# A change to a kernel

A Trainium2 kernel in raw Bass. Each change is traced through the code before it is run; then its result is given, and at the end why.

## The inputs

The reference program's inputs, by name, type and shape:

~~~text
x: float32 [32, 64, 128]
ctx_1024: float32 [32, 64, 128]
mask_BxS2_bf1: bool [32, 64]
L0_xattn_sa_wq: float32 [128, 1024]
L0_xattn_sa_bq: float32 [1024]
L0_xattn_sa_wk: float32 [128, 1024]
L0_xattn_sa_bk: float32 [1024]
L0_xattn_sa_wv: float32 [128, 1024]
L0_xattn_sa_bv: float32 [1024]
L0_xattn_sa_wo: float32 [1024, 128]
L0_xattn_sa_bo: float32 [128]
L0_xattn_ca_wq: float32 [128, 1024]
L0_xattn_ca_bq: float32 [1024]
L0_xattn_ca_wk: float32 [128, 1024]
L0_xattn_ca_bk: float32 [1024]
L0_xattn_ca_wv: float32 [128, 1024]
L0_xattn_ca_bv: float32 [1024]
L0_xattn_ca_wo: float32 [1024, 128]
L0_xattn_ca_bo: float32 [128]
L0_xattn_ffn_w1: float32 [128, 512]
L0_xattn_ffn_b1: float32 [512]
L0_xattn_ffn_w2: float32 [512, 128]
L0_xattn_ffn_b2: float32 [128]
L0_xattn_ln1_g: float32 [128]
L0_xattn_ln1_b: float32 [128]
L0_xattn_ln2_g: float32 [128]
L0_xattn_ln2_b: float32 [128]
L0_xattn_ln3_g: float32 [128]
L0_xattn_ln3_b: float32 [128]
L1_xattn_Wq: float32 [128, 1024]
L1_xattn_Wk: float32 [128, 1024]
L1_xattn_Wv: float32 [128, 1024]
L1_xattn_Wo: float32 [1024, 128]
L1_xattn_ln_gamma: float32 [128]
L1_xattn_ln_beta: float32 [128]
~~~

## The kernel

This version passes the check below. Parts that the changes do not touch are left out, as marked.

~~~python
from contextlib import ExitStack
import numpy as np
import concourse.bass as bass
from concourse import mybir
ALU = mybir.AluOpType
ACT = mybir.ActivationFunctionType
F32 = mybir.dt.float32
F32R = mybir.dt.float32r
BF16 = mybir.dt.bfloat16
AX_X = mybir.AxisListType.X
B, S, E = 32, 64, 128
H, D = 16, 64
PAIRS = H // 2
UNITS = B // 2
CU = 2
CT = CU * 128
LAYERS = 3
N = LAYERS * UNITS
FFN = 512
FC = FFN // 128
HALF = PAIRS // 2
NEG = -1.0e30
BANKS = 4
FIRST, END = -2, N + 2
def projected(u):
    g = u // 2 + 1
    return g if g < N // 2 else None
def ffn_chunk(u):
    g = (u - 5) // 2
    return g if u % 2 and UNITS // 2 <= g < UNITS else None
def attends(u):
    return 0 <= u < N
def turns(u):
    return 0 <= u - 1 < N
def finishes(u):
    return 0 <= u - 2 < N
def rotary(u):
    return projected(u) is not None and projected(u) * 2 // UNITS == 2
def split_heads(u):
    return 2 * UNITS <= u < N
def heads_in_ring(u):
    return finishes(u) and u >= 2 * UNITS
def turned_in(u):
    return projected(u + 1) if u % 2 else projected(u)
def turn_in_step(g):
    return 2 * g - 3 if by_head(2 * g - 2) else 2 * g - 2
def by_head(u):
    return attends(u) and rotary(u)
def fills(u):
    heads = [("O", b, "A") for b in range(2)] if heads_in_ring(u) else []
    turn_in = [("T", 0, "AD")] if u % 2 == 0 and projected(u) is not None and not by_head(u) else []
    values = [("V", j, "A") for j in range(2)] if attends(u) else []
    probabilities = [("P", j, "A") for j in range(2)] if turns(u) else []
    result = [("Y", 0, "D")] if finishes(u) else []
    project = []
    if projected(u) is not None:
        name = "K" if u % 2 else "Q"
        for j in range(4):
            project.append((name + "r", j, "D") if rotary(u) else (name, j, "ADAA"[j]))
    late = u > 0 and u % UNITS == 0
    early, late = ([], values) if late else (values, [])
    next_in = [("T", 0, "AD")] if u % 2 and by_head(u + 1) else []
    if by_head(u):
        ffn = [("FT", 0, "AD")], [("F1", 0, "A"), ("F1", 1, "A")], [("F2", 0, "D")]
        into, inside, outof = ffn if ffn_chunk(u) is not None else ([], [], [])
        return project[:2] + heads + project[2:] + into + values + inside + result + probabilities + outof + next_in
    if ffn_chunk(u) is not None:
        k = len(project) // 2
        return heads + early[:1] + [("FT", 0, "AD")] + early[1:] + probabilities + project[:2] + [("F1", 0, "A")] \
            + project[2:k] + [("F1", 1, "D")] + project[k:] + [("F2", 0, "D")] + result + late + next_in
    if u % 2:
        return heads + early + probabilities + project + result
    k = len(project) // 2
    return heads + turn_in + early + probabilities + project[:k] + result + project[k:] + late
class Tally:
    def __init__(self, events):
        self.events = {u: [tuple(e) for e in events(u)] for u in range(FIRST, END)}
    def before(self, u):
        return sum(len(self.events[v]) for v in range(FIRST, u))
    def at(self, u, *event):
        return self.before(u) + self.events[u].index(event) + 1
FILL = Tally(lambda u: [(n, j) for n, j, _ in fills(u)])
EMPTY_A = Tally(lambda u: [(n, j) for n, j, who in fills(u) if "A" in who])
EMPTY_D = Tally(lambda u: [(n, j) for n, j, who in fills(u) if "D" in who])
ALL_FILLS = [(u, n, j, who) for u in range(FIRST, END) for n, j, who in fills(u)]
SCORED = Tally(lambda u: [()] if attends(u) else [])
SHIFTED = Tally(lambda u: [(0,), (1,)] if attends(u) and not by_head(u) else [])
EXPED = Tally(lambda u: [(0,), (1,)] if attends(u) else [])
NORMED = Tally(lambda u: [(0,), (1,)] if attends(u) else [])
WEIGHTED = Tally(lambda u: [()] if finishes(u) and not heads_in_ring(u) else [])
HEADED = Tally(lambda u: [(0,), (1,)] if finishes(u) and not heads_in_ring(u) else [])
def by_vector(u):
    return u == END - 1
def vector_steps(u):
    softmax = [("sum",), ("recip",)] + ([] if split_heads(u) else [("rinv",)]) if attends(u) else []
    ffn = [("fstat", 0), ("fstat", 1), ("fmv", 0), ("fmv", 1), ("fgain", 0), ("fgain", 1)] if ffn_chunk(u) is not None else []
    ffn_out = [("fout", 0), ("fout", 1)] if ffn_chunk(u - 1) is not None else []
    result = [("stat",), ("mv",)] if finishes(u) else []
    quick = [("gain",), ("out",)] if by_vector(u) else []
    maxima = ([("max", 0)] if split_heads(u) else [("max", 0), ("max", 1)]) if attends(u) else []
    if by_head(u):
        return maxima + ([] if split_heads(u) else [("eighth",)]) + result + ffn + ffn_out + softmax
    return maxima + softmax + ffn + result + ffn_out + quick
VSTEP = Tally(vector_steps)
LN_STEPS = ["eps", "rstd", "mr", "scaled", "norm", "gain"]
def residual_steps(u):
    return [("rbias",), ("rbo",), ("res",)] if finishes(u) and u - 2 < 2 * UNITS else []
PSTEP = Tally(lambda u: residual_steps(u)
              + ([("fres",)] if ffn_chunk(u) is not None else [])
              + ([(n, 0) for n in (LN_STEPS[:2] if by_vector(u) else LN_STEPS + ["out"])] if finishes(u) else [])
              + ([("feps",), ("frstd",)] if ffn_chunk(u) is not None else []))
ROTATED = Tally(lambda u: [(n, j) for n, j, _ in fills(u) if n[1:] == "r"])
def vector_order(u):
    emptied = [("empty", at) for at, (_, _, who) in enumerate(fills(u)) if "D" in who]
    if not attends(u):
        return (emptied[:1] + [("weights", 0), ("weights", 1)] + emptied[1:]) if u < 0 else emptied
    before = [("norm", u - 1, 0), ("norm", u - 1, 1)] if by_head(u - 1) else []
    ffn_out = [("fout", 0)] if ffn_chunk(u - 1) is not None else []
    if by_head(u):
        return [("max", 0)] + ([] if split_heads(u) else [("max", 1)]) + [("weights", 0)] + emptied[:4] + before + emptied[4:] \
            + ffn_out + [("sum", 0)]
    head = [("max", 0)] + ([] if split_heads(u) else [("max", 1)]) + before + [("shift", 0), ("shift", 1), ("weights", 0)]
    n = 1 if u % 2 == 0 and projected(u) is not None or ffn_chunk(u) is not None else 0
    return head + emptied[:n] + [("sum", 0)] + emptied[n:n + 1] + [("norm", u, 0)] + emptied[n + 1:n + 2] \
        + [("norm", u, 1)] + emptied[n + 2:] + ffn_out
def build(nc, a, out):
    ctx = ExitStack()
    with ctx:
        def sb(name, shape, dt=F32):
            return ctx.enter_context(nc.sbuf_tensor(name, shape, dt))
        def psum(name):
            return ctx.enter_context(nc.psum_tensor(name, [128, 512], F32))
        def sem(name):
            return ctx.enter_context(nc.semaphore(name))
        X = sb("X", [128, UNITS, E])
        C = sb("C", [128, UNITS, E])
        xT_hi = sb("xT_hi", [128, 2, CU, 3 * S], F32R)
        xT_lo = sb("xT_lo", [128, 2, CU, 3 * S], F32R)
        cT_hi = sb("cT_hi", [128, UNITS // CU, CU, 3 * S], F32R)
        cT_lo = sb("cT_lo", [128, UNITS // CU, CU, 3 * S], F32R)
        w_raw = [sb(f"w{n}_raw", [128, H * D]) for n in "qkv"]
        w_hi = [sb(f"w{n}_hi", [128, H * D], F32R) for n in "qkv"]
# ... lines 143 to 163 left out
        vv = sb("vv", [128, 2, 2, PAIRS, D])
        probs = sb("probs", [128, 2, H, S])
        probsT = sb("probsT", [128, 2, 512])
        headsT = sb("headsT", [128, PAIRS, 2, S])
# ... lines 168 to 192 left out
        ps_a = ctx.enter_context(nc.psum_tensor("ps_a", [128, 4, 512], F32))
# ... lines 194 to 212 left out
        bvwo_read = sem("bvwo_read")
        filled = sem("filled")
        act_emptied = sem("act_emptied")
        dve_emptied = sem("dve_emptied")
        scored = sem("scored")
        shifted = sem("shifted")
        exped = sem("exped")
        normed = sem("normed")
        weighted = sem("weighted")
        headed = sem("headed")
        dve_step = sem("dve_step")
# ... lines 224 to 229 left out
        def weight(layer, which):
            return a[prefix[layer] + (("w" if layer < 2 else "W") + which)]
        def rows(ap):
            return ap.partition_broadcast(128)
        N_CONST = 2
        EYES, CAUSAL, W1_SPLIT = 4, 7, 9
        READY = 4
        FIRST_MASKED, FIRST_VALID, MASKED, VALID, OTHER_VALID, FOLD = 2, 5, 7, 10, 13, 17
        def parts_ready(layer, n):
            return layer + (2 if n == 0 else 1)
        def new_weights(u, after_input=False):
            if u < 0:
                return {(-2, False): (0, 0), (-2, True): (0, 1), (-1, False): (0, 2)}.get((u, after_input))
            if not after_input and UNITS - 3 <= u <= 2 * UNITS and u % UNITS in (13, 14, 0):
                return (u + 3) // UNITS, {13: 0, 14: 1, 0: 2}[u % UNITS]
            return None
        def inputs_of(g):
            layer, place = g * CU // UNITS, g % (UNITS // CU)
            x = (xT_hi[:, g % 2, :, :], xT_lo[:, g % 2, :, :])
            return x, (cT_hi[:, place, :, :], cT_lo[:, place, :, :]) if layer else x
        def by_unit(columns):
            return columns.rearrange("e (u t) -> e u t", u=CU)
        def turned(j):
            a, b = (turn[:, j % 2, k, :].rearrange("d (h t) -> d h t", h=2) for k in range(2))
            return a, b[:, ::-1, :]
        def ring(u, at):
            return ps_p[(FILL.before(u) + at) % BANKS]
        def head_bank(u, b):
            return ring(u, head_at(u) + b) if heads_in_ring(u) else ps_a[:, 2 + b, :]
        def head_at(u):
            return [n for n, _, _ in fills(u)].index("O")
        @block.sync
        def _(sp):
# ... lines 263 to 282 left out
            sp.dma_start(C[:, :, :], context).then_inc(late_loaded, 16)
            result = out.rearrange("(u b) s e -> (b s) u e", b=2)
            for u in range(1, END + 1):
                if u in (1, UNITS + 1):
# ... lines 287 to 290 left out
                if u == UNITS + 3:
                    sp.wait_ge(filled, FILL.at(UNITS + 1, "Y", 0))
                    sp.dma_start(wo[:, 0, :, :], weight(2, "o").rearrange("(p r) e -> r p e", r=128)).then_inc(wo_loaded, 16)
                done = u - 3
                if 2 * UNITS <= done < N:
# ... lines 296 to 299 left out
                    v = done % 2
                    sp.dma_start(result[:, done % UNITS:done % UNITS + 1, :], y_out[:, v:v + 1, :]).then_inc(stored[v], 16)
            for v in range(2):
                sp.wait_ge(stored[v], 16 * UNITS // 2)
        @block.tensor
        def _(pe):
            mm = nc.tensor.matmul
            def split_product(dst, w, x):
                mm(dst, w[0], x[0], start=True, stop=False)
                mm(dst, w[0], x[1], start=False, stop=False)
                return mm(dst, w[1], x[0], start=False, stop=True)
            def scores(u):
                par, v, layer = u // 2 % 2, u % 2, u // UNITS
                if by_head(u - 1):
                    pe.wait_ge(exped, EXPED.before(u))
                elif SHIFTED.before(u):
                    pe.wait_ge(shifted, SHIFTED.before(u))
                if layer == 2 and v == 0:
                    pe.wait_ge(rotated, ROTATED.before(u))
                elif v == 0:
                    pe.wait_ge(act_emptied, EMPTY_A.at(u - 1, "K", 3))
                    pe.wait_ge(dve_emptied, EMPTY_D.at(u - 1, "K", 1))
                if layer == 2:
                    if u == 2 * UNITS:
                        pe.wait_ge(setup_dve, FOLD)
                        pe.wait_ge(headed, HEADED.before(u))
                    for i in range(4):
                        for b in range(2):
# ... lines 328 to 341 left out
                    return
                for h in range(2):
                    for b in range(2):
                        of = slice(64 * h, 64 * h + 64)
                        m = mask[of, 0 if layer == 0 else 1, u % UNITS, b:b + 1, :]
                        mm(ps_a[64 * b:64 * b + 64, h ^ b, :], eye_bf[of, of], m.broadcast_to([64, 8, S]),
                           start=True, stop=False, skip_group_check=True)
                for p in range(PAIRS):
                    for h in range(2):
                        for b in range(2):
                            t = (2 * v + b) * S
                            of = slice(64 * h, 64 * h + 64)
                            last = mm(ps_a[64 * b:64 * b + 64, h ^ b, 64 * p:64 * p + 64],
                                      qT[of, par, p, t:t + S], kT[of, par, p, t:t + S],
                                      start=False, stop=True, skip_group_check=True)
                last.then_inc(scored, 1)
            def weight_values(u):
                w, last = u - 2, None
                pe.wait_ge(act_emptied, EMPTY_A.at(u - 1, "P", 1))
                if heads_in_ring(u):
                    for b in range(2):
                        bank_free(u, head_at(u) + b)
                for p in range(PAIRS):
                    for g in range(2):
                        for b in range(2):
                            c = g ^ b
                            of = slice(64 * g, 64 * g + 64)
                            q = 128 * (p % HALF) + 64 * b
                            before, last = last, mm(head_bank(u, b)[64 * c:64 * c + 64, 64 * p:64 * p + 64],
                                      vv[of, w % 2, c, p, :], probsT[of, p // HALF, q:q + 64],
                                      start=True, stop=True, skip_group_check=True)
                if heads_in_ring(u):
                    before.then_inc(filled, 1)
                    last.then_inc(filled, 1)
                else:
                    last.then_inc(weighted, 1)
            def bank_free(u, at):
                n = FILL.before(u) + at
                if n >= BANKS:
                    was_u, was_name, was_j, who = ALL_FILLS[n - BANKS]
                    if "A" in who:
                        pe.wait_ge(act_emptied, EMPTY_A.at(was_u, was_name, was_j))
                    if "D" in who:
                        pe.wait_ge(dve_emptied, EMPTY_D.at(was_u, was_name, was_j))
            def fill(u, at, name, j):
                bank = ring(u, at)
                bank_free(u, at)
                if name == "T":
                    g = turned_in(u)
                    layer, first = g * CU // UNITS, g * CU % UNITS
                    if layer == 0:
                        pe.wait_ge([first_x_loaded, second_x_loaded][g] if g < 2 else x_loaded, 16)
                    elif layer == 1:
                        pe.wait_ge(late_loaded, 32)
                        pe.wait_ge(pool_step, PSTEP.at(g * CU + 1 - UNITS + 2, "out", 0))
                    else:
                        pe.wait_ge(dve_step, VSTEP.at(g * CU + 6 - UNITS, "fout", 1))
                    for k in range(CU):
                        last = nc.tensor.transpose(bank[:, 128 * k:128 * k + 128], X[:, first + k, :], eye[:, :])
                    for k in range(CU if layer == 1 else 0):
                        last = nc.tensor.transpose(bank[:, CT + 128 * k:CT + 128 * k + 128], C[:, first + k, :], eye[:, :])
                elif name == "V":
                    if j == 0 and u % UNITS == 0:
                        pe.wait_ge(w_ready[2], parts_ready(u // UNITS, 2))
                    g, layer = u // 2, u // UNITS
                    if layer < 2:
                        pe.wait_ge(repeated, g + 1)
                    x = [s[:, u % 2, S * j:S * j + 2 * S] for s in inputs_of(g)[1]]
                    w = [s[:, :].rearrange("e (p h d) -> e p h d", h=2, d=D)[:, :, j, :] for s in (w_hi[2], w_lo[2])]
                    mm(bank[:, :], x[0], w[0], start=True, stop=False)
                    mm(bank[:, :], x[0], w[1], start=False, stop=False)
                    last = mm(bank[:, :], x[1], w[0], start=False, stop=True)
                elif name == "P":
                    pe.wait_ge(normed, NORMED.at(u - 1, j))
                    for pp in range(HALF):
                        at_head = 2 * (HALF * j + pp)
                        last = nc.tensor.transpose(bank[:, 128 * pp:128 * pp + 128],
                                                   probs[:, (u - 1) % 2, at_head:at_head + 2, :].rearrange("q h k -> q (h k)"),
                                                   eye[:, :])
                elif name[0] in "QK":
                    n_w = "QK".index(name[0])
                    g = projected(u)
                    x = [s[:, :, 0:2 * S] for s in inputs_of(g)[n_w]]
                    if j == 0:
                        pe.wait_ge(act_emptied, EMPTY_A.at(turn_in_step(g), "T", 0))
                        pe.wait_ge(dve_emptied, EMPTY_D.at(turn_in_step(g), "T", 0))
                        if g * CU % UNITS == 0:
                            pe.wait_ge(w_ready[n_w], parts_ready(g * CU // UNITS, n_w) - (1 if name == "Q" and g == 0 else 0))
                    if (name, j, g) == ("Q", 2, 0):
                        pe.wait_ge(w_ready[0], 2)
                    for k in range(2):
                        of = slice(256 * j + k, 256 * j + 256, 2) if name[1:] == "r" else slice(128 * (2 * j + k), 128 * (2 * j + k) + 128)
                        last = split_product(by_unit(bank[:, CT * k:CT * k + CT]),
                                             [s[:, of] for s in (w_hi[n_w], w_lo[n_w])], x)
                elif name == "Y":
                    if heads_in_ring(u):
                        pe.wait_ge(act_emptied, EMPTY_A.at(u, "O", 1))
                    else:
                        pe.wait_ge(headed, HEADED.at(u, 1))
# ... lines 441 to 443 left out
                    for p in range(PAIRS):
                        last = mm(bank[:, 0:E], headsT[:, p, :, :].rearrange("r b q -> r (b q)"), wo[:, layer % 2, p, :],
                                  start=(p == 0), stop=(p == PAIRS - 1))
                elif name == "FT":
                    pe.wait_ge(pool_step, PSTEP.at(u - 2, "out", 0))
                    for v in range(2):
                        k = (u - 5 + v) % 4
                        last = nc.tensor.transpose(bank[:, 128 * v:128 * v + 128], x2[:, k, :], eye[:, :])
                elif name == "F1":
                    if j == 0:
                        pe.wait_ge(setup_pool, W1_SPLIT)
                        pe.wait_ge(act_emptied, EMPTY_A.at(u, "FT", 0))
                        pe.wait_ge(dve_emptied, EMPTY_D.at(u, "FT", 0))
                    for k in range(2):
# ... lines 458 to 461 left out
                else:
                    if by_head(u):
                        pe.wait_ge(act_emptied, EMPTY_A.at(u, "F1", 1))
                    else:
                        pe.wait_ge(act_emptied, EMPTY_A.at(u, "F1", 0))
                        pe.wait_ge(dve_emptied, EMPTY_D.at(u, "F1", 1))
                    for v in range(2):
                        for c in range(FC):
                            last = mm(bank[:, E * v:E * v + E], hT[:, c, 128 * v:128 * v + 128], w2[:, c, :],
                                      start=(c == 0), stop=(c == FC - 1))
                last.then_inc(filled, 1)
            def bias_of_values():
                pe.wait_ge(bv_folded, 2)
                for layer in range(2):
                    last = mm(ps_a[:, 2 + layer, 0:E], ones, turn[:, layer, :, :].rearrange("r h d -> r (h d)")[:, 0:E],
                              start=True, stop=True)
                    last.then_inc(bvwo_done, 1)
            def keep_clock(n):
                for _ in range(n):
                    mm(ps_a[:, 0, 0:128], eye[:, :], eye[:, :], start=True, stop=True)
            pe.wait_ge(setup_pool, EYES)
            keep_clock(2)
            for u in range(FIRST, END):
# ... lines 485 to 488 left out
                if u == 2:
                    pe.wait_ge(bvwo_read, 2)
                if finishes(u) and not heads_in_ring(u):
                    weight_values(u)
                for at, (name, j, _) in enumerate(fills(u)):
                    if (name, j) == ("O", 0):
                        weight_values(u)
                    elif name != "O":
                        fill(u, at, name, j)
                    if u == FIRST and name == "T":
                        keep_clock(4)
                if u == 1:
                    bias_of_values()
        @block.scalar
        def _(act):
            def empty(u, at, name, j):
                bank = ring(u, at)
                act.wait_ge(filled, FILL.before(u) + at + 1)
                if name == "O":
                    ins = nc.scalar.activation(headsT[:, :, j, :], bank[:, :].rearrange("r (p q) -> r p q", q=S), ACT.Copy)
                elif name == "T":
                    g = turned_in(u)
                    for k, (hi, _) in enumerate(inputs_of(g)[:2 if g * CU // UNITS == 1 else 1]):
                        ins = nc.scalar.activation(hi[:, :, 0:2 * S], by_unit(bank[:, CT * k:CT * k + CT]), ACT.Copy)
                elif name == "FT":
                    ins = nc.scalar.activation(x2T_hi[:, :], bank[:, 0:CT], ACT.Copy)
                elif name == "V":
                    ins = nc.scalar.activation(vv[:, u % 2, j, :, :].rearrange("k p d -> k (p d)"), bank[:, :], ACT.Copy)
                elif name == "P":
                    ins = nc.scalar.activation(probsT[:, j, :], bank[:, :], ACT.Copy)
                elif name in ("Q", "K"):
                    g = projected(u)
                    to, bias = (qT, bq) if name == "Q" else (kT, bk)
                    for k in range(2):
                        p = 2 * j + k
                        ins = nc.scalar.activation(to[:, g % 2, p, :], bank[:, CT * k:CT * k + CT], ACT.Identity,
                                                   bias=bias[:, g * CU // UNITS, p:p + 1])
                elif name == "F1":
                    for k in range(2):
                        c = 2 * j + k
                        ins = nc.scalar.activation(hT[:, c, :], bank[:, CT * k:CT * k + CT], ACT.Relu,
                                                   bias=b1[:, c:c + 1])
                ins.then_inc(act_emptied, 1)
            def heads_out(u):
                act.wait_ge(weighted, WEIGHTED.at(u))
                for b in range(2):
                    nc.scalar.activation(headsT[:, :, b, :], head_bank(u, b).rearrange("r (p q) -> r p q", q=S), ACT.Copy)\
                      .then_inc(headed, 1)
            def exponentials(u, j):
                if by_head(u):
                    act.wait_ge(dve_step, VSTEP.at(u, "max", 0) if split_heads(u) else VSTEP.at(u, "eighth"))
                    for n in range(8 * j, 8 * j + 8):
                        if split_heads(u):
                            scale, bank, k = 1.0, n % 4, n // 4
                            at = 4 * bank + k
                        else:
                            scale, bank, k = float(D) ** -0.5, n % 2, n // 2
                            at = PAIRS * bank + k
                        ins = nc.scalar.activation(probs[:, u % 2, n, :], ps_a[:, bank, 64 * k:64 * k + 64], ACT.Exp,
                                                   bias=top[:, at:at + 1], scale=scale)
                    ins.then_inc(exped, 1)
                    return
                act.wait_ge(shifted, SHIFTED.at(u, j))
                if split_heads(u):
                    p = probs[:, u % 2, :, :].rearrange("q (f m) k -> q m f k", m=4)[:, 2 * j:2 * j + 2, :, :]
                    nc.scalar.activation(p, p, ACT.Exp).then_inc(exped, 1)
                    return
                p = probs[:, u % 2, j::2, :]
                nc.scalar.activation(p, p, ACT.Exp, scale=float(D) ** -0.5).then_inc(exped, 1)
            def split_high(u, after_input=False):
                if new_weights(u, after_input) is None:
                    return
                layer, n = new_weights(u, after_input)
                if (layer, n) == (0, 0):
                    act.wait_ge(half_loaded, 16)
                    nc.scalar.activation(w_hi[0][:, 0:H * D // 2], w_raw[0][:, 0:H * D // 2], ACT.Copy).then_inc(w_hi_ready[0], 1)
                    act.wait_ge(w_loaded[0], 16)
                    nc.scalar.activation(w_hi[0][:, H * D // 2:H * D], w_raw[0][:, H * D // 2:H * D], ACT.Copy)\
                      .then_inc(w_hi_ready[0], 1)
                    return
                act.wait_ge(w_loaded[n], 16 * (layer + 1))
                if layer:
                    act.wait_ge(filled, FILL.before(u))
                ins = nc.scalar.activation(w_hi[n][:, :], w_raw[n][:, :], ACT.Copy)
                ins.then_inc(w_hi_ready[n], 1)
            for u in range(FIRST, END):
                if u != FIRST:
                    split_high(u)
                if u == 2:
                    act.wait_ge(const_loaded, 16 * N_CONST)
                if finishes(u) and not heads_in_ring(u):
                    heads_out(u)
                waiting = list(range(2)) if attends(u) else []
                if by_head(u):
                    for at, (name, j, who) in enumerate(fills(u)):
                        if "A" not in who:
                            continue
                        while waiting and ((name, j) == ("V", 0) or (name, j) == ("O", 0) and len(waiting) == 2):
                            exponentials(u, waiting.pop(0))
                        empty(u, at, name, j)
                    continue
                for at, (name, j, who) in enumerate(fills(u)):
                    if "A" not in who:
                        continue
                    if waiting and name not in ("O", "T"):
                        exponentials(u, waiting.pop(0))
                    empty(u, at, name, j)
                    if name == "T":
                        if u == FIRST:
                            split_high(u)
                        split_high(u, after_input=True)
                        if u == -2:
                            act.wait_ge(first_loaded, 16)
                for j in waiting:
                    exponentials(u, j)
        @block.vector
        def _(dve):
            V = nc.vector
            def empty(u, at):
                name, j, _ = fills(u)[at]
                bank = ring(u, at)
                if name[1:] == "r":
                    if j >= 2:
                        dve.wait_ge(rotated, ROTATED.at(u, name, j - 2))
                    elif ROTATED.before(u):
                        dve.wait_ge(rotated, ROTATED.before(u))
                if name in ("T", "FT"):
                    dve.wait_ge(act_emptied, EMPTY_A.at(u, name, j))
                else:
                    dve.wait_ge(filled, FILL.before(u) + at + 1)
                if name == "T":
                    g = turned_in(u)
                    for k, (hi, lo) in enumerate(inputs_of(g)[:2 if g * CU // UNITS == 1 else 1]):
                        ins = V.tensor_tensor(lo[:, :, 0:2 * S], by_unit(bank[:, CT * k:CT * k + CT]),
                                              hi[:, :, 0:2 * S].bitcast(F32), ALU.subtract)
                elif name == "FT":
                    ins = V.tensor_tensor(x2T_lo[:, :], bank[:, 0:CT], x2T_hi[:, :].bitcast(F32), ALU.subtract)
                elif name in ("Q", "K"):
                    g = projected(u)
                    to, bias = (qT, bq) if name == "Q" else (kT, bk)
                    for k in range(2):
                        p = 2 * j + k
                        ins = V.tensor_scalar(to[:, g % 2, p, :], bank[:, CT * k:CT * k + CT],
                                              bias[:, g * CU // UNITS, p:p + 1], None, ALU.add)
                elif name[1:] == "r":
                    ins = V.tensor_tensor(turn[:, j % 2, :, :].rearrange("d a (h b t) -> d a h b t", h=2, t=S),
                                          bank[:, None, :].broadcast_to([128, 2, 512])
                                          .rearrange("d a (h b t) -> d a h b t", h=2, t=S),
                                          rope[:, "QK".index(name[0]), :, None, :].broadcast_to([128, 4, 4, S])
                                          .rearrange("d (a h) b t -> d a h b t", a=2), ALU.mult)
                elif name == "F1":
                    for k in range(2):
                        c = 2 + k
                        ins = V.tensor_scalar(hT[:, c, :], bank[:, CT * k:CT * k + CT], b1[:, c:c + 1], 0.0,
                                              ALU.add, ALU.max)
                elif name == "F2":
                    dve.wait_ge(pool_step, PSTEP.at(u, "fres"))
                    ins = V.tensor_tensor(fz[:, :, :], bank[:, 0:2 * E].rearrange("t (v e) -> t v e", v=2),
                                          fres[:, :, :], ALU.add)
                elif name == "Y":
                    add, unit = res[:, None, :], (u - 2) % UNITS
                    if residual_steps(u):
                        dve.wait_ge(pool_step, PSTEP.at(u, "res"))
                    else:
                        dve.wait_ge(pool_step, PSTEP.at(u - 2, "out", 0))
                        add = X[:, unit:unit + 1, :]
                    ins = V.tensor_tensor(z[:, u % 2:u % 2 + 1, :], bank[:, None, 0:E], add, ALU.add)
                ins.then_inc(dve_emptied, 1)
# ... lines 657 to 667 left out
                if name == "Y":
# ... lines 669 to 672 left out
                    if by_vector(u):
# ... lines 674 to 680 left out
                        V.scalar_tensor_tensor(y_out[:, v, :], z[:, v, :], small[:, 1:2], shift_[:, 3, :],
                                               ALU.mult, ALU.add).then_inc(dve_step, 1)
            def ffn_out(u):
                dve.wait_ge(pool_step, PSTEP.at(u - 1, "frstd"))
                for v in range(2):
                    dve.wait_ge(dve_step, VSTEP.at(u - 1, "fgain", v))
                    V.scalar_tensor_tensor(X[:, (u - 6 + v) % UNITS, :], fz[:, v, :], frstd[:, v:v + 1], shift_[:, 2, :],
                                           ALU.mult, ALU.add).then_inc(dve_step, 1)
            def score_heads(u, j):
                if split_heads(u):
                    return ps_a[:, 2 * j:2 * j + 2, 0:256].rearrange("q m (f k) -> q m f k", k=S)
                return ps_a[:, j, :].rearrange("q (p k) -> q p k", k=S)
            def maximum(u, j):
                dve.wait_ge(scored, SCORED.at(u))
                if split_heads(u):
                    V.tensor_reduce(top[:, :].rearrange("q (m f) -> q m f", m=4),
                                    ps_a[:, :, 0:256].rearrange("q m (f k) -> q m f k", k=S), AX_X, ALU.max,
                                    negate=by_head(u)).then_inc(dve_step, 1)
                else:
                    V.tensor_reduce(top[:, PAIRS * j:PAIRS * j + PAIRS], score_heads(u, j), AX_X, ALU.max)\
                     .then_inc(dve_step, 1)
                    if by_head(u) and j == 1:
                        dve.wait_ge(dve_step, VSTEP.at(u, "max", 1))
                        V.tensor_scalar(top[:, :], top[:, :], -float(D) ** -0.5, None, ALU.mult).then_inc(dve_step, 1)
            def shift(u, j):
                dve.wait_ge(dve_step, VSTEP.at(u, "max", 0 if split_heads(u) else j))
                if split_heads(u):
                    V.tensor_tensor(probs[:, u % 2, :, :].rearrange("q (f m) k -> q m f k", m=4)[:, 2 * j:2 * j + 2, :, :],
                                    score_heads(u, j),
                                    top[:, :].rearrange("q (m f) -> q m f", m=4)[:, 2 * j:2 * j + 2, :, None]
                                    .broadcast_to([128, 2, 4, S]), ALU.subtract).then_inc(shifted, 1)
                else:
                    V.tensor_tensor(probs[:, u % 2, j::2, :], score_heads(u, j),
                                    top[:, PAIRS * j:PAIRS * j + PAIRS, None].broadcast_to([128, PAIRS, S]), ALU.subtract)\
                     .then_inc(shifted, 1)
            def sums(u):
                if u == 0:
                    keys_at_all(0, slice(0, READY), FIRST_MASKED, FIRST_VALID)
                dve.wait_ge(exped, EXPED.at(u, 1))
                V.tensor_reduce(total[:, :], probs[:, u % 2, :, :], AX_X, ALU.add).then_inc(dve_step, 1)
                dve.wait_ge(dve_step, VSTEP.at(u, "sum"))
                V.reciprocal(inv[:, :], total[:, :]).then_inc(dve_step, 1)
                if split_heads(u):
                    return
                dve.wait_ge(dve_step, VSTEP.at(u, "recip"))
                unit = u % UNITS
                V.tensor_scalar(rinv[:, :], inv[:, :], valid[:, u // UNITS, unit:unit + 1], None, ALU.mult)\
                 .then_inc(dve_step, 1)
            def normalise(u, j):
                if j == 0:
                    dve.wait_ge(dve_step, VSTEP.at(u, "recip" if split_heads(u) else "rinv"))
                p = probs[:, u % 2, 8 * j:8 * j + 8, :]
                factor = inv if split_heads(u) else rinv
                V.tensor_tensor(p, p, factor[:, 8 * j:8 * j + 8, None].broadcast_to([128, 8, S]), ALU.mult)\
                 .then_inc(normed, 1)
            def split_rest(u, after_input):
                if new_weights(u, after_input) is None:
                    return
                layer, n = new_weights(u, after_input)
# ... lines 740 to 749 left out
            def masks(units, count):
                V.tensor_scalar(mask[:, 1, units, :, :], mask_u8[:, units, :, :], -NEG, NEG, ALU.mult, ALU.add)\
                 .then_inc(setup_dve, 1)
                dve.wait_ge(setup_dve, count - 1)
                n = units.stop - units.start
                V.tensor_tensor(mask[:, 0, units, :, :].rearrange("q u b k -> q (u b) k"),
                                mask[:, 1, units, :, :].rearrange("q u b k -> q (u b) k"),
                                causal[:, None, :].broadcast_to([128, 2 * n, S]), ALU.min).then_inc(setup_dve, 1)
            def keys_at_all(kind, units, masked, count):
                dve.wait_ge(setup_dve, masked)
                for b in range(2):
                    of = slice(64 * b, 64 * b + 64)
                    V.tensor_reduce(valid[of, kind, units], mask[of, kind, units, b, :], AX_X, ALU.max).then_inc(setup_dve, 1)
                dve.wait_ge(setup_dve, count - 1)
                V.tensor_scalar(valid[:, kind, units], valid[:, kind, units], NEG / 2, None, ALU.is_gt).then_inc(setup_dve, 1)
                dve.wait_ge(setup_dve, count)
            def before_m1():
                dve.wait_ge(mask_loaded, 16)
                dve.wait_ge(setup_pool, CAUSAL)
                masks(slice(0, READY), FIRST_MASKED)
            def before_2():
                dve.wait_ge(const_loaded, 16 * N_CONST)
                masks(slice(READY, UNITS), MASKED)
                for layer in range(2):
                    dve.wait_ge(bvwo_done, layer + 1)
                    V.tensor_copy(bvwo[:, layer, :], ps_a[:, 2 + layer, 0:E]).then_inc(bvwo_read, 1)
            V.memset(valid[:, 2, :], 1.0)
            for u in range(FIRST, END):
# ... lines 778 to 790 left out
                for name, *which, j in vector_order(u):
                    if name == "max":
                        maximum(u, j)
                    elif name == "shift":
                        shift(u, j)
                    elif name == "sum":
                        sums(u)
                    elif name == "norm":
                        normalise(which[0], j)
                    elif name == "fout":
                        ffn_out(u)
                    elif name == "weights":
                        split_rest(u, j == 1)
                        if u == -2 and j == 1:
                            dve.wait_ge(first_loaded, 16)
                    else:
                        empty(u, j)
        @block.gpsimd
        def _(pool):
            G = nc.gpsimd
            def chain(u, *event):
                pool.wait_ge(pool_step, PSTEP.at(u, *event))
            def settled(u, *event):
                if PSTEP.at(u, *event) > 1:
                    pool.wait_ge(pool_step, PSTEP.at(u, *event) - 1)
            def repeat(u):
                pool.wait_ge(act_emptied, EMPTY_A.at(u, "T", 0))
                pool.wait_ge(dve_emptied, EMPTY_D.at(u, "T", 0))
                for part in inputs_of(projected(u))[1]:
                    last = G.tensor_copy(part[:, :, 2 * S:3 * S], part[:, :, 0:S].bitcast(F32))
                last.then_inc(repeated, 1)
            def rotate(u, groups):
                for j in groups:
                    name, to = ("Kr", kT) if u % 2 else ("Qr", qT)
                    pool.wait_ge(dve_emptied, EMPTY_D.at(u, name, j))
                    G.tensor_tensor(to[:, projected(u) % 2, 2 * j:2 * j + 2, :], *turned(j), ALU.add).then_inc(rotated, 1)
            def residual(u):
                layer, unit = (u - 2) // UNITS, (u - 2) % UNITS
                if u > 2:
                    pool.wait_ge(dve_emptied, EMPTY_D.at(u - 1, "Y", 0))
                settled(u, "rbias")
                G.tensor_tensor(zn[:, :], bvwo[:, layer, :], valid[:, layer, unit:unit + 1].broadcast_to([128, E]), ALU.mult)\
                 .then_inc(pool_step, 1)
                chain(u, "rbias")
                G.tensor_tensor(zn[:, :], zn[:, :], bo[:, layer, :], ALU.add).then_inc(pool_step, 1)
                chain(u, "rbo")
                G.tensor_tensor(res[:, :], zn[:, :], X[:, unit, :], ALU.add).then_inc(pool_step, 1)
            def layer_norm(u, src, stats, dst, n, eps):
                tt = G.tensor_tensor
# ... lines 840 to 882 left out
            def before_1():
                pool.wait_ge(first_loaded, 16)
                pool.wait_ge(wo_loaded, 32)
                for layer in range(2):
                    stage = turn[:, layer, :, :].rearrange("r h d -> r (h d)")
                    G.tensor_tensor(stage.rearrange("r (p d) -> r p d", p=PAIRS), wo[:, layer, :, :],
                                    bv[:, layer, :, None].broadcast_to([128, PAIRS, E]), ALU.mult).then_inc(bv_step, 1)
                    for k in range(3):
                        pool.wait_ge(bv_step, 3 * layer + k + 1)
                        half = 512 >> k
                        G.tensor_tensor(stage[:, 0:half], stage[:, 0:half], stage[:, half:2 * half], ALU.add)\
                         .then_inc(bv_step if k < 2 else bv_folded, 1)
            def before_2():
                pool.wait_ge(w1_loaded, 16)
                G.tensor_copy(w1_hi[:, :], w1_raw).then_inc(setup_pool, 1)
                pool.wait_ge(setup_pool, W1_SPLIT - 1)
                G.tensor_tensor(w1_lo[:, :], w1_raw, w1_hi[:, :].bitcast(F32), ALU.subtract).then_inc(setup_pool, 1)
                pool.wait_ge(const_loaded, 16 * N_CONST)
                pool.wait_ge(x_loaded, 16)
                pool.wait_ge(second_x_loaded, 16)
                pool.wait_ge(first_x_loaded, 16)
                pool.wait_ge(bvwo_read, 2)
# ... lines 905 to 927 left out
_INS = ['x', 'ctx_1024', 'mask_BxS2_bf1',
# ... lines 929 to 934 left out
def rotary_tables():
    inv_freq = (1.0 / 10000.0 ** (np.arange(0, D, 2, dtype=np.float32) / np.float32(D))).astype(np.float32)
    angle = np.arange(S, dtype=np.float32)[None, :] * np.tile(inv_freq, 4)[:, None]
    cos, sin = np.cos(angle).astype(np.float32), np.sin(angle).astype(np.float32)
    keys = np.stack([cos, cos, sin, -sin], axis=1)
    return np.ascontiguousarray(np.stack([keys * np.float32(D ** -0.5), keys], axis=1))
def kernel(**inputs):
# ... lines 942 to 954 left out
    aps = {name: nc.dram_tensor("in_" + name, v.shape, mybir.dt.from_np(v.dtype), kind="ExternalInput").ap()
           for name, v in arrays.items()}
    out = nc.dram_tensor("out_0", (B, S, E), F32, kind="ExternalOutput").ap()
# ... lines 958 to 961 left out
~~~

## The check

Each version is built for the chip and then run in the instruction-level simulator with its race detector on. The run must end, and the outputs must be finite and agree with the reference within bounds. A version can fail by a data race, a semaphore race, a deadlock, NaN or inf, wrong values, a read of memory that it has not written, or a refusal by the build. The simulator fills memory that was never written with NaN and refuses most reads of bytes that still belong to an earlier tile. The race detector takes semaphore waits and drains, with what follows from them, as order. Queue order serves between TensorE's matmuls and transposes, except in the row-tile case below; on another engine it does not order a compute instruction's write after an earlier compute instruction's read, whatever the distance. It also counts as data races, when nothing orders them, two engines on one PSUM bank and 32-partition quadrant, reads included; two matmuls from different row tiles of one tiling mode into one bank and quadrant; and two Pool instructions in which different Q7 cores both read or both write the same 16 partitions, the cores being counted from each operand's start partition. A wait on an engine's compute instruction covers its earlier compute instructions. Most reads of SBUF or PSUM bytes last written under another tensor's name are refused, padding included.

## Change 1, to the kernel above

~~~diff
--- before.py
+++ after.py
@@ -46,11 +46,14 @@
     return 2 * g - 3 if by_head(2 * g - 2) else 2 * g - 2
 def by_head(u):
     return attends(u) and rotary(u)
+def defers(u):
+    return by_head(u) and u > 2 * UNITS - 1
 def fills(u):
     heads = [("O", b, "A") for b in range(2)] if heads_in_ring(u) else []
     turn_in = [("T", 0, "AD")] if u % 2 == 0 and projected(u) is not None and not by_head(u) else []
     values = [("V", j, "A") for j in range(2)] if attends(u) else []
-    probabilities = [("P", j, "A") for j in range(2)] if turns(u) else []
+    probabilities = [("P", j, "A") for j in range(2)] if turns(u) and not defers(u) else []
+    deferred = [("PP", j, "A") for j in range(2)] if defers(u - 1) else []
     result = [("Y", 0, "D")] if finishes(u) else []
     project = []
     if projected(u) is not None:
@@ -63,7 +66,7 @@
     if by_head(u):
         ffn = [("FT", 0, "AD")], [("F1", 0, "A"), ("F1", 1, "A")], [("F2", 0, "D")]
         into, inside, outof = ffn if ffn_chunk(u) is not None else ([], [], [])
-        return project[:2] + heads + project[2:] + into + values + inside + result + probabilities + outof + next_in
+        return deferred + into + project[:2] + heads + project[2:] + values + inside + result + probabilities + outof + next_in
     if ffn_chunk(u) is not None:
         k = len(project) // 2
         return heads + early[:1] + [("FT", 0, "AD")] + early[1:] + probabilities + project[:2] + [("F1", 0, "A")] \
@@ -71,7 +74,7 @@
     if u % 2:
         return heads + early + probabilities + project + result
     k = len(project) // 2
-    return heads + turn_in + early + probabilities + project[:k] + result + project[k:] + late
+    return deferred + heads + turn_in + early + probabilities + project[:k] + result + project[k:] + late
 class Tally:
     def __init__(self, events):
         self.events = {u: [tuple(e) for e in events(u)] for u in range(FIRST, END)}
@@ -117,11 +120,14 @@
     before = [("norm", u - 1, 0), ("norm", u - 1, 1)] if by_head(u - 1) else []
     ffn_out = [("fout", 0)] if ffn_chunk(u - 1) is not None else []
     if by_head(u):
-        return [("max", 0)] + ([] if split_heads(u) else [("max", 1)]) + [("weights", 0)] + emptied[:4] + before + emptied[4:] \
-            + ffn_out + [("sum", 0)]
-    head = [("max", 0)] + ([] if split_heads(u) else [("max", 1)]) + before + [("shift", 0), ("shift", 1), ("weights", 0)]
+        n = 4 if ffn_chunk(u) is None else 5
+        turn_in = [e for e in emptied if fills(u)[e[1]][0] == "T"]
+        early, late = ([("weights", 0)], []) if u == 2 * UNITS else ([], [("weights", 0)])
+        return [("max", 0)] + ([] if split_heads(u) else [("max", 1)]) + emptied[:n - 2] + early + emptied[n - 2:n] + before \
+            + [e for e in emptied[n:] if e not in turn_in] + ffn_out + [("sum", 0)] + late + turn_in
+    head = [("max", 0)] + ([] if split_heads(u) else [("max", 1)]) + before + [("shift", 0), ("shift", 1)]
     n = 1 if u % 2 == 0 and projected(u) is not None or ffn_chunk(u) is not None else 0
-    return head + emptied[:n] + [("sum", 0)] + emptied[n:n + 1] + [("norm", u, 0)] + emptied[n + 1:n + 2] \
+    return head + emptied[:n] + [("sum", 0)] + emptied[n:n + 1] + [("weights", 0), ("norm", u, 0)] + emptied[n + 1:n + 2] \
         + [("norm", u, 1)] + emptied[n + 2:] + ffn_out
 def build(nc, a, out):
     ctx = ExitStack()
@@ -357,7 +363,10 @@
                 last.then_inc(scored, 1)
             def weight_values(u):
                 w, last = u - 2, None
-                pe.wait_ge(act_emptied, EMPTY_A.at(u - 1, "P", 1))
+                if defers(u - 1):
+                    pe.wait_ge(act_emptied, EMPTY_A.at(u, "PP", 1))
+                else:
+                    pe.wait_ge(act_emptied, EMPTY_A.at(u - 1, "P", 1))
                 if heads_in_ring(u):
                     for b in range(2):
                         bank_free(u, head_at(u) + b)
@@ -411,12 +420,13 @@
                     mm(bank[:, :], x[0], w[0], start=True, stop=False)
                     mm(bank[:, :], x[0], w[1], start=False, stop=False)
                     last = mm(bank[:, :], x[1], w[0], start=False, stop=True)
-                elif name == "P":
-                    pe.wait_ge(normed, NORMED.at(u - 1, j))
+                elif name in ("P", "PP"):
+                    unit = u - len(name)
+                    pe.wait_ge(normed, NORMED.at(unit, j))
                     for pp in range(HALF):
                         at_head = 2 * (HALF * j + pp)
                         last = nc.tensor.transpose(bank[:, 128 * pp:128 * pp + 128],
-                                                   probs[:, (u - 1) % 2, at_head:at_head + 2, :].rearrange("q h k -> q (h k)"),
+                                                   probs[:, unit % 2, at_head:at_head + 2, :].rearrange("q h k -> q (h k)"),
                                                    eye[:, :])
                 elif name[0] in "QK":
                     n_w = "QK".index(name[0])
@@ -514,7 +524,7 @@
                     ins = nc.scalar.activation(x2T_hi[:, :], bank[:, 0:CT], ACT.Copy)
                 elif name == "V":
                     ins = nc.scalar.activation(vv[:, u % 2, j, :, :].rearrange("k p d -> k (p d)"), bank[:, :], ACT.Copy)
-                elif name == "P":
+                elif name in ("P", "PP"):
                     ins = nc.scalar.activation(probsT[:, j, :], bank[:, :], ACT.Copy)
                 elif name in ("Q", "K"):
                     g = projected(u)
@@ -535,6 +545,8 @@
                     nc.scalar.activation(headsT[:, :, b, :], head_bank(u, b).rearrange("r (p q) -> r p q", q=S), ACT.Copy)\
                       .then_inc(headed, 1)
             def exponentials(u, j):
+                if j == 0 and defers(u - 1):
+                    act.wait_ge(filled, FILL.at(u, "PP", 1))
                 if by_head(u):
                     act.wait_ge(dve_step, VSTEP.at(u, "max", 0) if split_heads(u) else VSTEP.at(u, "eighth"))
                     for n in range(8 * j, 8 * j + 8):
@@ -590,7 +602,7 @@
                 for at, (name, j, who) in enumerate(fills(u)):
                     if "A" not in who:
                         continue
-                    if waiting and name not in ("O", "T"):
+                    if waiting and name not in ("O", "T", "PP"):
                         exponentials(u, waiting.pop(0))
                     empty(u, at, name, j)
                     if name == "T":
~~~

### Trace

1. Diff in order.
 - `defers(u)` is new.
 - `fills`: `P` is dropped where `defers(u)`, and `PP` is added one step later. `FT` moves ahead of the projections in a by-head step. `deferred` is prefixed in two returns. This shifts every ring slot on the `ps_p` banks and the counts on `filled`, `act_emptied` and `dve_emptied`.
 - `vector_order`: in by-head steps `weights` goes late (except u=32) and `T` goes last. In other steps `weights` follows `sum`.
 - `weight_values`: picks the `PP` wait, guarding `probsT`.
 - `fill`: `PP` transposes `probs[:, unit % 2]` with `unit = u - 2`.
 - `empty` on ScalarE: `PP` goes to `probsT[:, j, :]`.
 - `exponentials`: one new wait on `filled`.
 - ScalarE loop: `PP` joins the names that do not trigger an exponential.

2. Ranges. `rotary` needs projected 16..23, so u = 30..45, and `by_head` has the same range. `defers` holds for u = 32..45, and `ffn_chunk` for odd u = 21..35. `PP` therefore appears at u = 33..46 for units 31..44. `P` appears at u = 1..31 and 46..48, for units 0..30 and 45..47. Every unit is turned exactly once. Step 46 has `projected` None, so it is not by-head. It is even, and it takes the last return, which carries `deferred`. Coverage closes.

3. Do the names resolve in `weight_values`? At u=32 `defers(31)` is false and `P` exists at 31 (unit 30, w=30). At u=33 `PP` is in step 33 (unit 31, w=31). At u=46 it is `PP` (44). At u=47 `defers(46)` is false and `P` at 46 exists (45). All indices resolve, and `PP` precedes `O` in each list.

4. Ring at u=33: PP0 PP1 FT Kr0 Kr1 O0 O1 Kr2 Kr3 V0 V1 F1,0 F1,1 Y F2 T, after Qr3 V0 V1 Y of step 32. PP0 needs Qr3 of 32, PP1 needs V0, FT needs V1 and Kr0 needs Y. Kr1 needs PP0, O0 needs PP1, O1 needs FT (both engines) and Kr2 needs Kr0. VectorE empties FT, Kr0, Kr1, Kr2, Kr3, then norm(32), Y, F2, fout, sum, T. ScalarE empties PP0, PP1 and FT before the exponentials. PP0 waits for norm(31), which VectorE did in step 32. No cycle shows in the printed waits. The Pool loop's order is in left-out lines, so that part is not proven.

5. Does `T` after `sum` block? `sum(33)` needs `exped(33,1)`. ScalarE issues that before V0, so before T. `T` on TensorE needs the F1,0 bank, freed by ScalarE. VectorE then finds `act_emptied` of T coming. Closed.

6. Late `weights`. New parts exist at u = 13, 14, 16, 29, 30, 32. At 30 the K weights follow `sum(30)`, and their first reader is Kr0 of step 31. At 32 the V weights sit between Qr1 and Qr3, and V0 of step 32 follows those fills. At 16 V is filled last, while `weights` follows only the first emptying after `sum`. At 29 the Q weights precede step 30. No wait is closed into a loop by the printed lines. The body of `split_rest` is partly left out.

7. `VSTEP` order at 31: maxima, eighth, result, ffn, softmax. The new vector order is max, max, FT and projections, norm(30), Y, F2, sum. These match, since `FT`, `T` and `weights` have no `VSTEP` entry.

8. Early `FT`: `x2[:, (u-5+v)%4]` at u=33 reads units 28 and 29 under `PSTEP.at(31, "out", 0)`, and out of step 31 is unit 29. The data exists. ScalarE's rewrite of `x2T_hi` follows `filled` of FT, behind the F1 matmuls of step 31 on TensorE's queue. Closed.

9. `probsT`: ScalarE writes it at PP of 33 after `filled` of PP0, and TensorE issued the reading matmuls of step 32 earlier. The Trainium skill (TensorE page) states that matmuls start and complete in program order. At 46 the `P` copies wait for fills after O0 and O1. Closed.

10. `probs` is the moved read. It has two slots, and unit u shares its slot with unit u-2. In the passing kernel the transposes of u-2 ran in step u-1, before `scores(u)`, so `scored(u)` covered them for every later writer. Now they run in step u, in the fill loop. The call of `scores` is in left-out lines 485 to 488, which stand before that loop. Who writes the slot in step u, and under what wait?

11. By-head steps 33..45: the writer is ScalarE's `Exp` into `probs[:, u % 2, n, :]`. The new `act.wait_ge(filled, FILL.at(u, "PP", 1))` runs at j=0, and both PP fills are complete at that value. For u=33 TensorE also waited for normed(31), so the earlier norm writes are ordered. j=1 follows the same wait. Closed.

12. Step 46 is not by-head. Its writer is first VectorE: `V.tensor_tensor(probs[:, u % 2, :, :]...` in `shift(46, j)`, slot 0. The vector order there is max(46), norm(45,0), norm(45,1), shift(46,0), shift(46,1), then sum(46) and the empty of `Y`. `shift` waits only `dve_step` for `("max", 0)`, and `maximum` waits `scored` for 46. `normalise(45)` waits `recip` of 45, which needs exped(45).

13. Readers of slot 0 in step 46: PP0 and PP1 transpose `probs[:, 44 % 2, ...]`, heads 0..7 and 8..15. They wait for normed(44) and bank space only. They come after `scores(46)`, so the increment of `scored` does not cover them. `shift(46,0)` writes heads 4f and 4f+1, that is 0, 1, 4, 5 and so on, which PP0 reads. The two operands overlap on all partitions.

14. Does another path order them? The new wait in `exponentials(46,0)` is on ScalarE and comes after `shifted(46,0)`, so too late. VectorE's first wait on `filled` in this step is in `empty` for `Y`, after both shifts. norm(45) involves slot 1 and step-45 events. Unchanged lines 778 to 790 stand ahead of the order loop and are unseen. No printed wait there or later covers PP(46).

15. norm(44) against shift(46) on VectorE: norm(45) waits `dve_step` of sum and recip 45, issued after norm(44), so these two are ordered. Only the TensorE read is open. If the write lands first, unit 44 also gets unnormalised scores of 46 as probabilities, but the unordered pair comes before that.

16. Forecast: slots, counts and names hold up through step 45. The handover at u=46 is guarded on ScalarE only, while VectorE's `shift` is the real first writer there. TensorE's PP transposes and that write have no order on any schedule, so a data race on `probs` is expected. A deadlock through the unseen Pool order is possible but has no printed support.

Verdict before the run: it fails with a data race (chance of passing: 6 in 100).

### Result

The version failed with a data race.

~~~text
RaceCondition: Single-core race (core 0)
WRITE(probs) without proper synchronization with prior op READ(probs) which is PE instruction #6021, but this WRITE is only synchronized with PE instructions through #6020.
Prior Instruction I-7186 :  PE Matmult wait:S[normed]>=89 out=[dt.float32@ps_p0_set:[[512, 128], [1, 128]]] in=[dt.float32@eye_set:[[128, 128], [1, 128]], dt.float32@probs_set:[[2048, 128], [1, 128]]] start_tensor_calc=True stop_tensor_calc=True is_transpose=True tile_size=(128, 128) tile_position=(0, 0) 
Current Instruction I-10461 : DVE TensorTensor wait:S[dve_step]>=357 out=[dt.float32@probs_set:[[2048, 128], [64, 2], [256, 4], [1, 64]]] in=[dt.float32@ps_a_set:[[2048, 128], [512, 2], [1, 256]], dt.float32@top_set:[[16, 128], [1, 8], [0, 64]]] op=AluOpType.subtract  update:S[shifted]++1
~~~

## Trying a fix

Steps 12 to 14 found this fault. The message's READ(probs), PE instruction #6021 waiting `normed` >= 89, is the first head-0..7 transpose of `PP` in step 46; its WRITE, waiting `dve_step` >= 357, is `shift(46, 0)`. VectorE needs the `filled` wait before either shift.

~~~diff
--- before.py
+++ after.py
@@ -716,4 +716,6 @@
                         V.tensor_scalar(top[:, :], top[:, :], -float(D) ** -0.5, None, ALU.mult).then_inc(dve_step, 1)
             def shift(u, j):
+                if j == 0 and defers(u - 1):
+                    dve.wait_ge(filled, FILL.at(u, "PP", 1))
                 dve.wait_ge(dve_step, VSTEP.at(u, "max", 0 if split_heads(u) else j))
                 if split_heads(u):
~~~

The wait acts only in step 46 and covers both `PP` transposes before either shift. `PP` 0 and 1 need the banks of Kr3 and V0 of step 45 and the norms of unit 44, all issued before the shifts, so no cycle appears. No count changes. `P` of unit 45 still precedes `scores(47)`. The remaining risk is a later fault in the last steps or in left-out lines that this race hid. Chance of passing: 88 in 100.

The patched version passed the check.

The run confirms that the wait in `shift` removes the race and that no later fault or deadlock fails the check; the patched version was not run on a chip. It cures the fault. Both `PP` fills are needed, since `shift(46, 0)` writes heads that each reads. VectorE gives up overlapping that shift with the transposes. The change's `filled` wait on ScalarE was redundant at u=46 already, since ScalarE empties both `PP` fills before `exponentials(46,0)`. That `P` precedes `scores(47)` rests on a left-out call.

## Why change 1 failed

The rule comes from the check: semaphore waits or drains, or what follows from them, must order a write after another engine's read. Before the change the transposes of unit 44 ran in step 45, so `scored` covered them; that rests on the left-out call of `scores`. The Trainium skill (architecture page) calls unsynced concurrent access to the same memory a real hazard, so a chip is exposed too: unit 44 could get shifted scores of unit 46.

The trace in hindsight. Steps 12 to 14 decided it: VectorE is the first writer at u=46, and its waits miss the `PP` reads. Some phrases are false. Step 1 says that the change "shifts every ring slot"; the slots of the steps before 31 and from 47 on stay as they were, and nothing later rests on it. Step 4 lists `fout` in VectorE's order at u=33, but `ffn_chunk(32)` is None, so `vector_order(33)` has no `fout`; nothing later rests on it. Step 14 says the ScalarE wait "comes after `shifted(46,0)`, so too late". In `exponentials` the `filled` wait stands before `act.wait_ge(shifted, SHIFTED.at(u, j))`; it fails to help because it holds ScalarE and not VectorE. The last sentence of step 14 holds only up to the shifts: the `exped` wait in `sums(46)` and the `filled` wait in `empty` for `Y` do cover the `PP` reads, but both come after the shifts. Steps 10 and 13 rested on `scores` being called before the fill loop, in left-out lines; the message fits that. Steps 4 and 6 left the Pool order and `split_rest` open. The patched version keeps the same ring and vector order, and the check found no deadlock there.

To carry over. When a read is deferred past the signal that used to cover it, find the first writer of the reused slot in every kind of step, above all the step where the special range ends, and check that a wait on this writer's own engine, before the write, orders it after the read, directly or through what other engines have waited for.
